# A change to a kernel

A Trainium2 kernel in Tile. Each change is traced through the code before it is run; then its result is given, and at the end why.

## The inputs

From the reference program:

~~~python
kernel_name = 'mk_xattn_ffn_d1_seqx_r4_4fec20'
~~~

The reference program's inputs, by name, type and shape:

~~~text
x: float32 [2, 1024, 256]
ctx_1024: float32 [2, 64, 256]
mask_BxS2_bk0: bool [2, 64]
L0_xattn_ln_x_w: float32 [256]
L0_xattn_ln_x_b: float32 [256]
L0_xattn_ln_l_w: float32 [256]
L0_xattn_ln_l_b: float32 [256]
L0_xattn_Wq: float32 [256, 512]
L0_xattn_Wkv: float32 [256, 1024]
L0_xattn_q_scale: float32 [64]
L0_xattn_k_scale: float32 [64]
L0_xattn_Wo: float32 [512, 256]
L0_xattn_ln_o_w: float32 [256]
L0_xattn_ln_o_b: float32 [256]
L0_ffn_router_w: float32 [256, 16]
L0_ffn_expert_bias: float32 [16]
L0_ffn_shared_w1: float32 [1, 256, 1024]
L0_ffn_shared_w2: float32 [1, 256, 1024]
L0_ffn_shared_w3: float32 [1, 1024, 256]
L0_ffn_routed_w1: float32 [16, 256, 256]
L0_ffn_routed_w2: float32 [16, 256, 256]
L0_ffn_routed_w3: float32 [16, 256, 256]
~~~

## The kernel

This version passes the check below. Parts that the changes do not touch are left out, as marked.

~~~python
from contextlib import ExitStack
from itertools import cycle
import concourse.bass as bass
import concourse.tile as tile
from concourse import mybir
from concourse.masks import make_identity
from concourse._compat import with_exitstack
F32 = mybir.dt.float32
U8 = mybir.dt.uint8
I32 = mybir.dt.int32
AF = mybir.ActivationFunctionType
ALU = mybir.AluOpType
AX = mybir.AxisListType
P = 128
LN_EPS = 1e-5
L2_EPS = 1e-12
SCALE = 8.0
MASKED = 1e30
BIG = 3e38
@with_exitstack
def kernel_body(ctx: ExitStack, tc: tile.TileContext, a: dict, out: bass.AP):
    nc = tc.nc
    x, lat = a["x"], a["ctx_1024"]
    B, S, D = x.shape
    M = lat.shape[1]
    wq, wkv, wo = a["L0_xattn_Wq"], a["L0_xattn_Wkv"], a["L0_xattn_Wo"]
    INNER = wq.shape[1]
    DH = 64
    H = INNER // DH
    NC = D // P
    NI = INNER // P
    NT = S // P
    NK = NT + 1
    KEYS = S + M
    E = a["L0_ffn_router_w"].shape[1]
    RH = a["L0_ffn_routed_w1"].shape[2]
    NS, _, SH = a["L0_ffn_shared_w1"].shape
    NRC = RH // P
    NTT = B * NT
    TB = 512
    HB = TB // 2
    NL = 2 * NTT + E - 1
    NF = 2 * NTT + E // 4
    TG = 2
    GW = TG * P
    NG = NT // TG
    BEHIND = 2
    EARLY = 2
    const = ctx.enter_context(tc.tile_pool(name="const", bufs=1))
    keep = ctx.enter_context(tc.tile_pool(name="keep", bufs=1))
    prob = ctx.enter_context(tc.tile_pool(name="prob", bufs=2))
    PW = 4 * S
    def hand():
        return prob.tile([P, PW], F32, tag="p", name="hand")
    at = ExitStack()
    ac = at.enter_context(tc.tile_pool(name="ac", bufs=1))
    pj = ExitStack()
    pw = pj.enter_context(tc.tile_pool(name="pw", bufs=1, side="right"))
    wkv_sb = pw.tile([P, NC, 2 * INNER], F32, name="wkv_sb")
    wq_sb = pw.tile([P, NC, INNER], F32, name="wq_sb")
    wo_sb = ac.tile([P, NI, D], F32, name="wo_sb")
    rw_sb = const.tile([P, NC, E], F32, name="rw_sb")
    xs = [keep.tile([P, NT, D], F32, name=f"x{b}") for b in range(B)]
    cs = [pw.tile([M, D], F32, name=f"c{b}") for b in range(B)]
    wkv_c = wkv.rearrange("(c p) f -> p c f", p=P)
    def load_x(b, t, n):
        nc.sync.dma_start(
            out=xs[b][:, t : t + n, :], in_=x[b, t * P : (t + n) * P, :].rearrange("(t p) d -> p t d", p=P)
        )
# ... lines 70 to 84 left out
    def column(name):
        t = ac.tile([P, NC], F32, name=f"col_{name}")
        with nc.allow_non_contiguous_dma(reason="a short vector, one element per partition"):
            nc.gpsimd.dma_start(out=t, in_=a[name].rearrange("(c p) -> p c", p=P))
        return t
    def head_column(name):
        t = ac.tile([P, 1], F32, name=f"col_{name}")
        for r in range(P // DH):
            nc.gpsimd.dma_start(
                out=t[r * DH : (r + 1) * DH, :], in_=a[name].rearrange("(d o) -> d o", o=1)
            )
        return t
    def row(pool, name, n):
        t = pool.tile([P, n], F32, name=f"row_{name}")
        nc.gpsimd.dma_start(out=t, in_=a[name].partition_broadcast(P))
        return t
    neghalf = const.tile([P, NT], F32, name="neghalf")
    nc.gpsimd.memset(neghalf, -0.5)
    ident = const.tile([P, P], F32, name="ident")
    make_identity(nc, ident)
    llw, llb = column("L0_xattn_ln_l_w"), column("L0_xattn_ln_l_b")
    zero = ac.tile([P, 1], F32, name="zero")
    nc.gpsimd.memset(zero, 0.0)
    warm = ac.tile([P, 1], F32, name="warm")
    nc.scalar.activation(warm, zero, AF.Identity)
    tri = const.tile([P, P], F32, name="tri")
    ones = const.tile([P, P], F32, name="ones")
    tileno = const.tile([P, NL + 1], F32, name="tileno")
    upto = const.tile([P, NL + 1], F32, name="upto")
    revidx = const.tile([P, E], F32, name="revidx")
    def sorting_constants():
        revidx_i = const.tile([P, E], I32, name="revidx_i")
        nc.gpsimd.iota(revidx_i, pattern=[[-1, E]], base=E, channel_multiplier=0)
        nc.vector.tensor_copy(revidx, revidx_i)
        nc.gpsimd.memset(ones, 1.0)
        nc.gpsimd.affine_select(
            out=tri, in_=ones, pattern=[[1, P]], compare_op=ALU.is_gt, fill=0.0, base=0, channel_multiplier=-1
        )
        tileno_i = const.tile([P, NL + 1], I32, name="tileno_i")
        nc.gpsimd.iota(tileno_i, pattern=[[1, NL + 1]], base=0, channel_multiplier=0)
        nc.vector.tensor_copy(tileno, tileno_i)
        nc.vector.tensor_scalar(out=upto, in0=tileno, scalar1=float(P), scalar2=None, op0=ALU.mult)
    vecs = {}
    def vectors():
        vecs["q"], vecs["k"] = head_column("L0_xattn_q_scale"), head_column("L0_xattn_k_scale")
        vecs["x"] = column("L0_xattn_ln_x_w"), column("L0_xattn_ln_x_b")
    def late_rows():
        vecs["o"] = row(ac, "L0_xattn_ln_o_w", D), row(ac, "L0_xattn_ln_o_b", D)
        vecs["bias"] = row(const, "L0_ffn_expert_bias", E)
        for b in range(B):
            nc.gpsimd.dma_start(out=m32[b], in_=a["mask"][b].partition_broadcast(P))
        nc.gpsimd.memset(mbias[:, M : M + TB], 0.0)
    m32 = [ac.tile([P, M // 4], I32, name=f"m32_{b}") for b in range(B)]
    mbias = ac.tile([P, TB + 2 * M], F32, name="mbias")
    def set_mask(b):
        for o in (0, M + TB):
            nc.vector.tensor_scalar(
                out=mbias[:, o : o + M], in0=m32[b].bitcast(U8), scalar1=1.0, scalar2=MASKED,
                op0=ALU.subtract, op1=ALU.mult,
            )
    dram = ctx.enter_context(tc.tile_pool(name="dram", bufs=1, space=bass.MemoryType.DRAM))
    sorted_y = dram.tile([NF * P, D], F32, name="sorted_y")
    past_y = dram.tile([(NL - NF) * P, D], F32, name="past_y")
    h2 = dram.tile([NTT * P, D], F32, name="h2")
    h2T = dram.tile([NTT * P // HB, P, NC, HB], F32, name="h2T")
    logits = keep.tile([P, NTT, E], F32, name="logits")
    def power(pool, o, v, tag, op, const_, op1=None, const1=None):
        n = o.shape[1]
        t = pool.tile([P, NT], F32, tag=tag, name=tag)[: o.shape[0], :n]
        more = {} if op1 is None else {"op1": op1}
        nc.vector.tensor_scalar(out=t, in0=v, scalar1=const_, scalar2=const1, op0=op, **more)
        nc.gpsimd.tensor_tensor(out=o, in0=t, in1=neghalf[: o.shape[0], :n], op=ALU.pow)
    ANY, LITTLE, TP, PO, HALF, SHARED = "any", "little", "tp", "po", "half", "shared"
    STAT = "stat"
    LATER, FAR, SMALL = "later", "far", "small"
    done = []
    shared = {"parts": 0}
    def load_block(n):
        nc.gpsimd.dma_start(out=shared["hT"][n % 2], in_=h2T[n])
    def expert(n):
        sw12, sw3, gT = shared["sw12"], shared["sw3"], shared["gT"]
# ... lines 166 to 168 left out
        for f in range(SH // P):
# ... lines 170 to 173 left out
            for i in range(2):
                for c in range(NC):
                    nc.tensor.matmul(
                        ph[:, i, :], sw12[:, c, i, f * P : (f + 1) * P], hT[:, c, :],
                        start=(c == 0), stop=(c == NC - 1),
                    )
            sl = shared["sl"][f % 2]
            nc.scalar.activation(sl, ph[:, 0, :], AF.Silu)
            shared["mark"] = nc.vector.tensor_tensor(out=gT[:, f, :], in0=ph[:, 1, :], in1=sl, op=ALU.mult).ins
            shared["parts"] += 1
        for i in range(HB // P):
            yield SHARED
            g = n * HB // P + i
            po = shared["out"]()
            for f in range(SH // P):
                nc.tensor.matmul(
                    po, gT[:, f, i * P : (i + 1) * P], sw3[:, f, :], start=(f == 0), stop=(f == SH // P - 1)
                )
            xt = xs[g // NT][:, g % NT, :]
            shared["mark"] = nc.vector.tensor_tensor(out=xt, in0=po, in1=xt, op=ALU.add).ins
            shared["parts"] += 2
            if "store" in shared:
                shared["store"](g)
            else:
                done.append(g)
    class Pieces:
        def __init__(self, gen):
            self.gen = gen
            self.kind = next(gen, None)
        def run(self):
            self.kind = next(self.gen, None)
    every_kind = (ANY, STAT, LITTLE, TP, PO, HALF, SHARED, LATER, FAR, SMALL)
    def run_one(lanes, kinds=every_kind):
        for lane in lanes:
            while lane and lane[0].kind is None:
                lane.pop(0)
            if lane and lane[0].kind in kinds:
                kind = lane[0].kind
                lane[0].run()
                return kind
        return None
    ordered = {
        mybir.EngineType.PE, mybir.EngineType.DVE, mybir.EngineType.Activation,
        mybir.EngineType.Pool, mybir.EngineType.SP,
    }
    with at:
        wk = at.enter_context(tc.tile_pool(name="wk", bufs=2))
        sm = at.enter_context(tc.tile_pool(name="sm", bufs=4))
        raw_p = at.enter_context(tc.tile_pool(name="raw_p", bufs=2))
        kvp = at.enter_context(tc.tile_pool(name="kvp", bufs=1))
        big = at.enter_context(tc.tile_pool(name="big", bufs=2))
        ps_tp = at.enter_context(tc.tile_pool(name="ps_tp", bufs=2, space=bass.MemoryType.PSUM))
        ps_po = at.enter_context(tc.tile_pool(name="ps_po", bufs=1, space=bass.MemoryType.PSUM))
        NB = 5
        def stats(v, mv):
            st = sm.tile([P, nc.vector.BN_STATS_DIM], F32, tag="st", name="st")[: v.shape[0], :]
            nc.vector.bn_stats(out=st, in_=v)
            nc.vector.bn_aggr(out=mv, in_=st)
        def shift(mv, r):
            less = sm.tile([P, TG], F32, name="less")
            nc.vector.scalar_tensor_tensor(
                out=less, in0=mv[:, :, 0], scalar=-1.0, in1=r, op0=ALU.mult, op1=ALU.mult
            )
            return less
        kc = kvp.tile([P, NI, 2, M], F32, name="kc")
        vc = kvp.tile([P, NI, 2, DH], F32, name="vc")
        def clear():
            nc.gpsimd.memset(kc, 0.0)
            nc.gpsimd.memset(vc, 0.0)
        def transposes_of(n):
            return ps_tp.tile([P, 4, P], F32, tag="tp", name=n)
        def normalized(b, xhT):
            xt, ct = xs[b], cs[b]
            NP = NT // 2
            mv = [sm.tile([P, 2, 2], F32, name=f"mvx{g}", bufs=2) for g in range(NP)]
            r = [sm.tile([P, 2], F32, name=f"rx{g}", bufs=2) for g in range(NP)]
            mvc = sm.tile([P, 2], F32, name="mvc")[:M, :]
            rc = sm.tile([P, 1], F32, name="rc")[:M, :]
            def measured(g):
                stats(xt[:, 2 * g, :], mv[g][:, 0, :])
                if b > 0:
                    yield STAT
                stats(xt[:, 2 * g + 1, :], mv[g][:, 1, :])
                power(sm, r[g], mv[g][:, :, 1], "ve", ALU.mult, 1.0 + LN_EPS, ALU.add, LN_EPS * LN_EPS)
            def context_measured():
                stats(ct, mvc)
                power(sm, rc, mvc[:, 1:2], "ve", ALU.add, LN_EPS)
            yield STAT
            yield from measured(0)
# ... lines 263 to 266 left out
            for g in range(NP):
                yield ANY
                by_act = b > 0 or g > 0
                less = shift(mv[g], r[g]) if by_act else None
                xns = []
                for k in range(2):
                    xn = wk.tile([P, D], F32, tag="hn", name="xn", bufs=4)
                    x_ = xt[:, 2 * g + k, :]
                    if not by_act:
                        nc.vector.tensor_scalar(
                            out=xn, in0=x_, scalar1=mv[g][:, k, 0:1], scalar2=r[g][:, k : k + 1],
                            op0=ALU.subtract, op1=ALU.mult,
                        )
                    else:
                        nc.scalar.activation(
                            xn, x_, AF.Identity, bias=less[:, k : k + 1], scale=r[g][:, k : k + 1]
# ... lines 283 to 286 left out
                for k, xn in enumerate(xns):
                    for c in range(NC):
                        nc.tensor.transpose(pst[:, 2 * c + k, :], xn[:, c * P : (c + 1) * P], ident)
                o = 2 * g * P
                for c in range(NC):
# ... lines 292 to 303 left out
            if b == 0:
                sorting_constants()
            else:
                context_measured()
                yield ANY
            cn = wk.tile([P, D], F32, tag="hn", name="cn", bufs=4)[:M, :]
            nc.vector.tensor_scalar(
                out=cn, in0=ct, scalar1=mvc[:, 0:1], scalar2=rc, op0=ALU.subtract, op1=ALU.mult
            )
            yield TP
            psc = transposes_of("psc")[:, :NC, :M]
            for c in range(NC):
                nc.tensor.transpose(psc[:, c, :], cn[:, c * P : (c + 1) * P], ident[:M, :M])
            for c in range(NC):
                for o in (S, KEYS):
                    nc.scalar.activation(
                        xhT[:, c, o : o + M], psc[:, c, :], AF.Identity,
                        bias=vecs["x"][1][:, c : c + 1], scale=vecs["x"][0][:, c : c + 1],
                    )
        def project(pp, xhT, cols, w, w0):
            for c in range(NC):
                nc.tensor.matmul(
                    pp, xhT[:, c, cols], w[:, c, w0 : w0 + INNER], start=(c == 0), stop=(c == NC - 1)
                )
        def norms(pp, squares):
            n = pp.shape[0]
            sq = squares[:n, :]
            nc.scalar.activation(sq, pp, AF.Square)
            ss = sm.tile([P, H], F32, name="ss")[:n, :]
            nc.vector.tensor_reduce(
                out=ss, in_=sq.rearrange("p (h d) -> p h d", d=DH), axis=AX.X, op=ALU.add
            )
            rn = sm.tile([P, H], F32, name="rn")[:n, :]
            power(sm, rn, ss, "se", ALU.max, L2_EPS * L2_EPS)
            return rn
        def l2_normed(pp, rn, ring):
            n = pp.shape[0]
            nn = next(ring)[:n, :]
            nc.vector.tensor_tensor(
                out=nn.rearrange("p (h d) -> p h d", d=DH),
                in0=pp.rearrange("p (h d) -> p h d", d=DH),
                in1=rn.unsqueeze(2).to_broadcast([n, H, DH]),
                op=ALU.mult,
            )
            return nn
        def transposed(nn):
            n = nn.shape[0]
            pt = transposes_of("pt")[:, :, :n]
            for c in range(NI):
                nc.tensor.transpose(pt[:, c, :], nn[:, c * P : (c + 1) * P], ident[:n, :n])
            return pt
        def project_values(xhT, tv, v, pv):
            project(pv, xhT, slice(tv * P, (tv + 1) * P), wkv_sb, INNER)
            if tv < NT:
                nc.scalar.copy(v[:, tv, :], pv)
            else:
                for r in range(2):
                    rows = slice(r * DH, (r + 1) * DH)
                    nc.scalar.copy(
                        vc[rows, :, r, :],
                        pv[rows, :].rearrange("p (j r d) -> p j r d", r=2, d=DH)[:, :, r, :],
                    )
        def projections(b, xhT, ps_pp, between, before_v):
            kT = kvp.tile([P, NI, S], F32, name="kT")
            qT = kvp.tile([P, NI, S], F32, name="qT")
            v = None
            own = hand()
            squares = own[:, :INNER]
            ring = cycle([own[:, (1 + i) * INNER : (2 + i) * INNER] for i in range(3)])
            def bank(n):
                return ps_pp.tile([P, INNER], F32, tag="pp", name="pp")[:n, :]
            raw, normed = [], []
            def normalize(keep_):
                while len(raw) > keep_:
                    which, t, pp, rn = raw.pop(0)
                    normed.append((which, t, l2_normed(pp, rn, ring)))
            def turn(keep_):
                while len(normed) > keep_:
                    which, t, nn = normed.pop(0)
                    pt = transposed(nn)
                    if t == NT:
                        for r in range(2):
                            rows = slice(r * DH, (r + 1) * DH)
                            nc.vector.tensor_scalar(
                                out=kc[rows, :, r, :], in0=pt[rows, :, :], scalar1=vecs["k"][rows, :],
                                scalar2=None, op0=ALU.mult,
                            )
                    elif which == "k":
                        nc.vector.tensor_scalar(
                            out=kT.rearrange("p j (k t x) -> p j k t x", k=4, t=NT)[:, :, :, t, :],
                            in0=pt.rearrange("p j (k x) -> p j k x", k=4), scalar1=vecs["k"], scalar2=None, op0=ALU.mult,
                        )
                    else:
                        nc.scalar.activation(
                            qT[:, :, t * P : (t + 1) * P], pt, AF.Identity, bias=0.0, scale=vecs["q"]
                        )
            def values_of(tv):
                nonlocal v
                if v is None:
                    v = kvp.tile([P, NT, INNER], F32, name="v")
                project_values(xhT, tv, v, bank(P))
            early = list(range(EARLY))
            for t in range(NK):
                cols = slice(t * P, min((t + 1) * P, KEYS))
                n = cols.stop - cols.start
                for which in ("k", "q") if t < NT else ("k",):
                    pp = bank(n)
                    project(pp, xhT, cols, wkv_sb if which == "k" else wq_sb, 0)
                    raw.append((which, t, pp, norms(pp, squares)))
                    normalize(1)
                    turn(1)
                    before_v(t)
                if b == 0 and early:
                    values_of(early.pop(0))
                between(t)
            normalize(0)
# ... lines 420 to 426 left out
        def attended(b, g, oT, sums):
# ... lines 428 to 430 left out
            ri = sm.tile([P, TG, NI, 2], F32, name="ri", bufs=2)
            nc.vector.reciprocal(ri, sums)
            for i in range(TG):
                rw = wk.tile([P, NI, P], F32, tag="rw", name="rw", bufs=1)
                nc.gpsimd.tensor_copy(
                    rw.rearrange("p j (r d) -> p (j r) d", d=DH),
                    ri[:, i].rearrange("p j r -> p (j r)").unsqueeze(2).to_broadcast([P, H, DH]),
                )
                yield TP if i == 0 else SMALL
                rt = transposes_of("rt")
                for j in range(NI):
                    nc.tensor.transpose(rt[:, j, :], rw[:, j, :], ident)
                rb = wk.tile([P, NI, P], F32, tag="rw", name="rb", bufs=1)
                nc.scalar.copy(rb, rt)
                dst = oT[:, :, i * P : (i + 1) * P]
                nc.gpsimd.tensor_tensor(out=dst, in0=dst, in1=rb, op=ALU.mult)
            nc.gpsimd.tensor_tensor(out=xt, in0=xt, in1=vecs["o"][1].unsqueeze(1).to_broadcast(both), op=ALU.add)
            y = wk.tile(both, F32, tag="rw", name="y", bufs=1)
            mv = sm.tile([P, TG, 2], F32, name="mvo")
            for i in range(TG):
                yield TP
                y_ps = ps_tp.tile([P, TB], F32, tag="tp", name="y_ps")[:, :D]
                for c in range(NI):
                    nc.tensor.matmul(
                        y_ps, oT[:, c, i * P : (i + 1) * P], wo_sb[:, c, :], start=(c == 0), stop=(c == NI - 1),
                    )
                nc.scalar.copy(y[:, i, :], y_ps)
                yield STAT
                stats(y[:, i, :], mv[:, i, :])
            r = sm.tile([P, TG], F32, name="ro")
# ... lines 461 to 463 left out
            for i in range(TG):
                nc.scalar.activation(
                    y[:, i, :], y[:, i, :], AF.Identity, bias=less[:, i : i + 1], scale=r[:, i : i + 1]
                )
            nc.gpsimd.tensor_tensor(out=y, in0=y, in1=vecs["o"][0].unsqueeze(1).to_broadcast(both), op=ALU.mult)
            nc.gpsimd.tensor_tensor(out=xt, in0=xt, in1=y, op=ALU.add)
            yield LATER
            mv2 = sm.tile([P, TG, 2], F32, name="mv2")
# ... lines 472 to 475 left out
            r2 = sm.tile([P, TG], F32, name="r2b")
# ... lines 477 to 480 left out
            for i in range(TG):
                hn = wk.tile([P, D], F32, tag="hn", name="hn", bufs=4)
# ... lines 483 to 488 left out
            for i, hn in enumerate(hns):
                for c in range(NC):
                    nc.tensor.transpose(ph[:, 2 * c + i, :], hn[:, c * P : (c + 1) * P], ident)
            g0 = b * NT + g * TG
            hT = wk.tile([P, NC, GW], F32, tag="hT", name="hT", bufs=1)
            nc.scalar.copy(hT, ph.rearrange("p (c t) k -> p c (t k)", c=NC))
            for i, hn in enumerate(hns):
                nc.gpsimd.dma_start(out=h2[(g0 + i) * P : (g0 + i + 1) * P, :], in_=hn)
            nc.gpsimd.dma_start(out=h2T[g0 // TG], in_=hT)
            yield SMALL
            pr = transposes_of("pr")
            for i in range(TG):
                for c in range(NC):
                    nc.tensor.matmul(
                        pr[:, 0, i * E : (i + 1) * E], hT[:, c, i * P : (i + 1) * P], rw_sb[:, c, :],
                        start=(c == 0), stop=(c == NC - 1),
                    )
            nc.scalar.copy(logits[:, g0 : g0 + TG, :].rearrange("p t e -> p (t e)"), pr[:, 0, : TG * E])
        def attention(b, xhT, kT, qT, v, ps_sc, lanes, after_values):
            steps = [(g, j, i) for g in range(NG) for j in range(NI) for i in range(TG)]
            n = len(steps)
            state = {}
            Q = P // 4
            QW = S // 4
            def scores(u, part):
                g, j, i = steps[u]
                t = g * TG + i
                q = qT[:, j, t * P : (t + 1) * P]
                sc = state["sc", u, part] = ps_sc.tile([P, 2 + part, TB], F32, tag=f"sc{part}", name="sc")
                for r in range(2):
                    rows = slice(r * DH, (r + 1) * DH)
                    half = part if r == 0 else 1 - part
                    nc.tensor.matmul(
                        sc[:, r * (1 + part), :], q[rows, :], kT[rows, j, half * TB : (half + 1) * TB],
                        start=True, stop=True,
                    )
                if part == 1:
                    mid = sc[:, 1, :].rearrange("p (a k) -> p a k", k=M)[:, 0 :: TB // M - 1, :]
                    nc.tensor.matmul(mid, q, kc[:, j, :, :], start=True, stop=True)
            def maxima(u):
                both = state["p", u] = raw_p.tile([P, 2 * (KEYS + M)], F32, tag="raw", name="p")
                nm = state["nm", u] = sm.tile([P, 2, 2], F32, name="nm")
                for part in range(2):
                    sc = state.pop(("sc", u, part)).rearrange("p a k -> p (a k)")
                    for r in range(2):
                        n_ = TB + part * M
                        o = (0 if r == 0 else TB) if part == 0 else (0 if r == 0 else 2 * TB - M)
                        to = r * KEYS + (part * TB if r == 0 else (1 - part) * (TB + M))
                        bias = mbias[:, M - r * M : 2 * M - r * M + TB] if part else zero.to_broadcast([P, n_])
                        nc.vector.tensor_tensor_reduce(
                            out=both[:, to : to + n_], in0=sc[:, o : o + n_], in1=bias,
                            scale=-SCALE, scalar=nm[:, 0, r : r + 1] if part else BIG,
                            op0=ALU.add, op1=ALU.min, accum_out=nm[:, part, r : r + 1],
                        )
            def probs(u):
                g, j, i = steps[u]
                nm = state.pop(("nm", u))
                if i == 0 and j == 0:
                    state["sums", g] = sm.tile([P, TG, NI, 2], F32, name="sums", bufs=3)
                for r in range(2):
                    p = state["p", u][:, r * KEYS : (r + 1) * KEYS]
                    nc.scalar.activation(
                        p, p, AF.Exp, bias=nm[:, 1, r : r + 1], scale=-1.0,
                        accum_out=state["sums", g][:, i, j, r : r + 1],
                    )
            def blocks(u):
                i = steps[u][2]
                if i == 0:
                    state["blocks", u // TG] = hand().rearrange("p (k s e) -> p k s e", k=4, e=QW)
                nc.vector.transpose(
                    state["blocks", u // TG][:, :, 2 * i : 2 * i + 2, :].rearrange("p k r e -> p r k e"),
                    state["p", u].rearrange("p (r y) -> p r y", r=2)[:, :, :S].rearrange(
                        "p r (k e) -> p r k e", k=4
                    ),
                )
            def exchange(w):
                p = state.pop(("blocks", w))
                pT = state["pT", w] = big.tile([P, 4, PW // 4], F32, tag="big", name="pT")
                for d in range(4):
                    for a in (0, 2, 1, 3):
                        k = (a + d) % 4
                        nc.sync.dma_start(
                            out=pT[k * Q : (k + 1) * Q, a, :],
                            in_=p[a * Q : (a + 1) * Q, k, :, :].rearrange("p s e -> p (s e)"),
                        )
            def transpose_context(u):
                i = steps[u][2]
                if i == 0:
                    state["cT", u // TG] = wk.tile([P, GW], F32, tag="cT", name="cT", bufs=3)
                tp = transposes_of("tp")
                nc.tensor.transpose(tp[:, 0, :], state.pop(("p", u))[:, S : S + 2 * M], ident)
                nc.scalar.copy(state["cT", u // TG][:, i * P : (i + 1) * P], tp[:, 0, :])
            def values(w, half):
                g, j = divmod(w, NI)
                pT = state["pT", w]
                if half == 0:
                    state["po"] = ps_po.tile([P, TB], F32, tag="po", name="po")[:, :GW]
                po = state["po"]
                for c in range(0, NK // 2) if half == 0 else range(NK // 2, NK):
                    if c == NT:
                        nc.tensor.matmul(
                            po, vc[:, j, :, :].rearrange("p r d -> p (r d)"), state.pop(("cT", w)),
                            start=False, stop=True,
                        )
                        continue
                    for r in range(2):
                        h = 2 * j + r
                        mine = pT.rearrange("p a (i r c x) -> p r c i a x", i=TG, r=2, c=NT)[:, r, c]
                        nc.tensor.matmul(
                            po[r * DH : (r + 1) * DH, :], v[:, c, h * DH : (h + 1) * DH], mine,
                            start=(c == 0), stop=False,
                        )
                if half == 1:
                    if j == 0:
                        state["oT"] = wk.tile([P, NI, GW], F32, tag="oT", name="oT")
                    nc.scalar.copy(state["oT"][:, j, :], po)
                    del state["pT", w]
                    if j == NI - 1:
                        lanes[0].append(Pieces(attended(b, g, state.pop("oT"), state.pop(("sums", g)))))
            last = n // TG - 1
            late = list(range(EARLY, NT))
            set_mask(b)
            for part in range(2):
                scores(0, part)
            maxima(0)
            probs(0)
            for part in range(2):
                scores(1, part)
            for u in range(n):
                w, i = divmod(u, TG)
# ... lines 619 to 629 left out
                elif late and i == 0:
                    project_values(xhT, late.pop(0), v, ps_po.tile([P, TB], F32, tag="po", name="po"))
                if u + 2 < n:
                    scores(u + 2, 1)
                if w >= 2:
                    kind = run_one(lanes[:1], (LITTLE, ANY, STAT, LATER, SMALL))
                    if kind == SMALL:
                        run_one(lanes[:1], (LITTLE,))
                    run_one(lanes[1:2], (ANY, HALF) if kind == STAT else (ANY, STAT, HALF))
                elif late:
                    project_values(xhT, late.pop(0), v, transposes_of("pv").rearrange("p c k -> p (c k)"))
                if u == 2 * TG - 1:
                    loads = after_values()
                if i == TG - 1:
                    exchange(w)
                    if w >= 2:
                        next(loads, None)
            def rest():
                for w in (last - 1, last):
                    for half in range(2):
                        yield PO if w < last or half else FAR
                        values(w, half)
            assert not late
            lanes[0].insert(0, Pieces(rest()))
        def load_shared(sw12, sw3):
            for i, n in enumerate(("w1", "w2")):
                for c in range(NC):
                    yield
                    nc.gpsimd.dma_start(
                        out=sw12[:, c, i, :], in_=a[f"L0_ffn_shared_{n}"][0, c * P : (c + 1) * P, :]
                    )
            for f in range(0, SH // P, 2):
                yield
                nc.gpsimd.dma_start(
                    out=sw3[:, f : f + 2, :],
                    in_=a["L0_ffn_shared_w3"][0, f * P : (f + 2) * P, :].rearrange("(c p) f -> p c f", p=P),
                )
        with tc.manual_schedule(engines=ordered):
            lanes = [[], [], []]
            def is_far():
                left = [p for p in lanes[0] if p.kind is not None]
                return left and left[0].kind == FAR
            for b in range(B):
                if b == 0:
                    xhT = pw.tile([P, NC, KEYS + M], F32, name="xhT")
# ... lines 675 to 680 left out
                with tc.tile_pool(name="ps_pp", bufs=NB, space=bass.MemoryType.PSUM, reuse_waits="tile") as ps_pp:
                    pause = [0]
                    def unhurried(lanes_):
                        if pause[0]:
                            pause[0] -= 1
                            return
                        kind = run_one(lanes_, every_kind)
                        left = [p for p in lanes_[0] if p.kind is not None]
                        if kind == LITTLE or left and left[0].kind == LATER or kind == TP and left and left[0].kind == SMALL:
                            pause[0] = 2
                    def between(t):
                        while b == 0 and run_one(lanes[1:2], every_kind) and lanes[1][0].kind not in (TP, None):
                            pass
                        if b > 0 and not is_far():
                            unhurried(lanes[:1])
                    def before_v(t):
                        if b > 0 and (t >= BEHIND or not is_far()):
                            unhurried(lanes[:1])
# ... lines 699 to 701 left out
                def after_values():
                    if b + 1 < B:
                        following.append(pw.tile([P, NC, KEYS + M], F32, name="xhT"))
                        lanes[1].append(Pieces(normalized(b + 1, following[0])))
                        return iter(())
                    pj.close()
                    sw = ctx.enter_context(tc.tile_pool(name="sw", bufs=1, side="right", reuse_waits="tile"))
                    sw12 = sw.tile([P, NC, 2, SH], F32, name="sw12")
                    sw3 = sw.tile([P, SH // P, D], F32, name="sw3")
                    shared.update(sw12=sw12, sw3=sw3)
                    return load_shared(sw12, sw3)
                following = []
                with tc.tile_pool(name="ps_sc", bufs=1, space=bass.MemoryType.PSUM, reuse_waits="tile") as ps_sc:
                    attention(b, xhT, kT, qT, v, ps_sc, lanes, after_values)
                xhT = following[0] if following else None
                while run_one(lanes[1:2], every_kind):
                    pass
            with tc.tile_pool(name="ps_sh", bufs=1, space=bass.MemoryType.PSUM, reuse_waits="tile") as ps_sh:
                shared["hidden"] = lambda f: ps_sh.tile([P, 2, HB], F32, tag="ph", name="ph", bufs=3)
                shared["out"] = lambda: ps_sh.tile([P, D], F32, tag="po2", name="po2", bufs=2)
# ... lines 722 to 730 left out
                for _ in range(2):
                    run_one(lanes[:1])
                while True:
                    for _ in range(5 if is_far() else 1):
                        run_one(lanes[2:])
                    kind = run_one(lanes[:1])
# ... lines 737 to 740 left out
    with ExitStack() as ff:
        rp = ff.enter_context(tc.tile_pool(name="rp", bufs=1, reuse_waits="tile"))
        xp = ff.enter_context(tc.tile_pool(name="xp", bufs=3, reuse_waits="tile"))
        yp = ff.enter_context(tc.tile_pool(name="yp", bufs=3, reuse_waits="tile"))
        wr = ff.enter_context(tc.tile_pool(name="wr", bufs=1, reuse_waits="tile"))
        ps_h = ff.enter_context(tc.tile_pool(name="ps_h", bufs=2, space=bass.MemoryType.PSUM, reuse_waits="tile"))
        ps_o = ff.enter_context(tc.tile_pool(name="ps_o", bufs=2, space=bass.MemoryType.PSUM, reuse_waits="tile"))
        ps_t = ff.enter_context(tc.tile_pool(name="ps_t", bufs=2, space=bass.MemoryType.PSUM, reuse_waits="tile"))
        rw12 = wr.tile([P, NC, E, 2, RH], F32, name="rw12")
        rw3 = wr.tile([P, NRC, E, D], F32, name="rw3")
        landed = mybir.DependencyInfo(mybir.DependencyClass.Sync, mybir.DependencyReason.DATA)
        def load_experts():
            last = None
            for e0 in range(0, E, E // 2):
                es = slice(e0, e0 + E // 2)
                for c in range(NC):
                    rows = slice(c * P, (c + 1) * P)
                    for dst, n in ((rw12[:, c, es, 0, :], "w1"), (rw12[:, c, es, 1, :], "w2"), (rw3[:, c, es, :], "w3")):
                        yield
                        ins = nc.sync.dma_start(
                            out=dst, in_=a[f"L0_ffn_routed_{n}"][es, rows, :].rearrange("e p f -> p e f")
                        ).ins
                        if last is not None:
                            tc.add_manual_dep(ins, last.name, landed, reason="one at a time")
                        last = ins
        every = [P, NTT, E]
        def small(shape, name, dtype=F32, tag=""):
            return rp.tile(shape, dtype, name=name, tag=tag or name)
        route = {}
        def routing():
            yield ANY
            score = logits
            nc.vector.tensor_scalar(
                out=score, in0=score, scalar1=-1.0, scalar2=87.0, op0=ALU.mult, op1=ALU.min
            )
            nc.scalar.activation(score, score, AF.Exp)
            yield ANY
            nc.vector.tensor_scalar(out=score, in0=score, scalar1=1.0, scalar2=None, op0=ALU.add)
            nc.vector.reciprocal(score, score)
            sel = small(every, "sel", tag="t0")
            nc.vector.tensor_tensor(
                out=sel, in0=score, in1=vecs["bias"].unsqueeze(1).to_broadcast(every), op=ALU.add
            )
            best = small([P, NTT], "best")
            hot = [small(every, f"hot{k}") for k in range(2)]
            for k in range(2):
# ... lines 787 to 791 left out
                nc.vector.tensor_tensor(
                    out=hot[k], in0=hot[k], in1=revidx.unsqueeze(1).to_broadcast(every), op=ALU.mult
                )
                yield ANY
# ... lines 796 to 799 left out
                if k == 0:
                    nc.vector.scalar_tensor_tensor(
                        out=sel, in0=hot[0], scalar=-BIG, in1=sel, op0=ALU.mult, op1=ALU.add
                    )
            both = small(every, "both", tag="t1")
# ... lines 805 to 808 left out
            total = ps_t.tile(every, F32, tag="pt", name="total")
            nc.tensor.matmul(total.rearrange("p g e -> p (g e)"), ones, flat, start=True, stop=True)
            before = ps_t.tile(every, F32, tag="pt", name="before")
            nc.tensor.matmul(before.rearrange("p g e -> p (g e)"), tri, flat, start=True, stop=True)
            cum = [small(every, f"cum{i}") for i in range(2)]
            nc.vector.tensor_copy(cum[0], total)
# ... lines 815 to 835 left out
            tiles = small([P, E], "tiles")
# ... lines 837 to 851 left out
            nc.vector.tensor_tensor(out=first, in0=ends, in1=tiles, op=ALU.subtract)
            nc.vector.tensor_scalar(out=first, in0=first, scalar1=float(P), scalar2=None, op0=ALU.mult)
            nc.vector.tensor_tensor(
                out=row_, in0=row_, in1=first.unsqueeze(1).to_broadcast(every), op=ALU.add
            )
            rows, where = [], []
            for k in range(2):
                yield ANY
                picked = small(every, "picked", tag="t1")
                nc.vector.tensor_tensor(out=picked, in0=hot[k], in1=row_, op=ALU.mult)
                r = small([P, NTT], f"rows{k}")
                nc.vector.tensor_reduce(out=r, in_=picked, axis=AX.X, op=ALU.add)
                cut = small([P, NTT], "cut")
                nc.vector.tensor_scalar(out=cut, in0=r, scalar1=float(NF * P - 1), scalar2=None, op0=ALU.min)
                ri = small([P, NTT], f"rows_i{k}", I32)
                nc.vector.tensor_copy(ri, cut)
                rows.append(ri)
                where.append(r)
            route["rows"] = rows
            yield ANY
            past = small([1, NL, E], "past")
# ... lines 873 to 879 left out
            nc.vector.tensor_scalar(
                out=expert, in0=expert, scalar1=float(E - 1), scalar2=None, op0=ALU.min
            )
            expert_i = small([1, NL], "expert_i", I32)
# ... lines 884 to 905 left out
        GH = NTT // 2
        def tokens_of_rows(where):
            def part(n, *shape):
                nonlocal o
                o += n
                t = work[:, o - n : o]
                return t.rearrange("p (g n) -> p g n", g=GH) if not shape else t.rearrange(
                    "p (g i n) -> p g i n", g=GH, i=2
                )
            found = ps_t.tile([P, 2, NL], F32, tag="pt", name="found")
            def products(k, h, place, token):
                for g in range(GH):
                    nc.tensor.matmul(
                        found.rearrange("p i n -> p (i n)"), place[:, g, :],
                        token[:, g, :, :].rearrange("p i n -> p (i n)"),
                        start=(k == h == g == 0), stop=(k == h == 1 and g == GH - 1),
                    )
# ... lines 923 to 976 left out
        LEAD = 5
        fetched = {}
        def fetch(j):
            fetched[j] = xp.tile([P, D], F32, name="xr", bufs=LEAD + 1)
            nc.gpsimd.indirect_dma_start(
                out=fetched[j], out_offset=None, in_=h2[:, :],
                in_offset=bass.IndirectOffsetOnAxis(ap=route["tokens"][:, j : j + 1], axis=0),
            )
        def paced(ins):
            tc.add_manual_dep(ins, shared["mark"].name, landed, reason="its pace")
            return ins
        def routed(expert_i, tiles, dst):
            j0, j1 = tiles.start, tiles.stop
            xT, hid, gTs, es = {}, {}, {}, {}
            def enter(j):
                if j + LEAD < j1:
                    fetch(j + LEAD)
                xr = fetched.pop(j)
                pt = ps_t.tile([P, NC, P], F32, tag="pt", name="ptx")
                for c in range(NC):
                    nc.tensor.transpose(pt[:, c, :], xr[:, c * P : (c + 1) * P], ident)
                xT[j] = xp.tile([P, NC, P], F32, name="xT")
                nc.scalar.copy(xT[j], pt)
            def first(j):
# ... lines 1001 to 1008 left out
                ph = ps_h.tile([P, 2, RH], F32, tag=f"ph{j % 2}", name="phr")
# ... lines 1010 to 1016 left out
                sl = xp.tile([P, RH], F32, name="slr")
                nc.scalar.activation(sl, ph[:, 0, :], AF.Silu)
                hid[j] = xp.tile([P, RH], F32, name="hid")
                nc.vector.tensor_tensor(out=hid[j], in0=ph[:, 1, :], in1=sl, op=ALU.mult)
            def turn(j):
                pt = ps_t.tile([P, NRC, P], F32, tag="pt", name="ptg")
                for f in range(NRC):
                    nc.tensor.transpose(pt[:, f, :], hid[j][:, f * P : (f + 1) * P], ident)
                gTs[j] = xp.tile([P, NRC, P], F32, name="gTr")
                nc.vector.tensor_copy(gTs[j], pt)
            def second(j):
                po = ps_o.tile([P, D], F32, tag="po", name="por")
                w = rw3.rearrange("p c e d -> p c (e d)")
                for f in range(NRC):
                    nc.tensor.matmul(
                        po, gTs[j][:, f, :], w[:, f, bass.ds(es[j] * D, D)],
                        start=(f == 0), stop=(f == NRC - 1),
                    )
                y = yp.tile([P, D], F32, name="y")
                nc.scalar.copy(y, po)
                nc.scalar.dma_start(out=dst[(j - j0) * P : (j - j0 + 1) * P, :], in_=y)
# ... lines 1038 to 1046 left out
        def what_is_past():
# ... lines 1048 to 1050 left out
            for k in range(2):
# ... lines 1052 to 1058 left out
                for g in range(NTT):
                    y = yp.tile([P, D], F32, name="y")
# ... lines 1061 to 1070 left out
        def gathers():
            rows, gate = route["rows"], route["gate"]
            LATE = 5
# ... lines 1074 to 1093 left out
        def store(g):
            halves[g] = halves.get(g, 0) + 1
            if halves[g] < 2:
                return
            nc.sync.dma_start(
                out=out[g // NT, (g % NT) * P : (g % NT + 1) * P, :], in_=xs[g // NT][:, g % NT, :]
            )
# ... lines 1101 to 1103 left out
        RATE = 1.2
        LANDING = 2
        with tc.manual_schedule(engines=ordered - {mybir.EngineType.Pool}):
            shared["hidden"] = lambda f: ps_h.tile([P, 2, HB], F32, tag=f"ph{f % 2}", name="ph")
            shared["out"] = lambda: ps_o.tile([P, D], F32, tag="po", name="po2")
# ... lines 1109 to 1117 left out
            def next_shared():
                before = shared["parts"]
                run_one(lanes[2:])
                return shared["parts"] - before
# ... lines 1122 to 1150 left out
_INS = [
# ... lines 1152 to 1159 left out
def kernel(**inputs):
# ... lines 1161 to 1167 left out
    for name in _INS:
# ... lines 1169 to 1172 left out
        args[name] = nc.dram_tensor(
# ... lines 1174 to 1176 left out
    out = nc.dram_tensor("out_0_dram", arrays["in_x_dram"].shape, F32, kind="ExternalOutput").ap()
# ... lines 1178 to 1182 left out
~~~

## The check

Each version is built for the chip and then run in the instruction-level simulator with its race detector on. The run must end, and the outputs must be finite and agree with the reference within bounds. A version can fail by a data race, a semaphore race, a deadlock, NaN or inf, wrong values, a read of memory that it has not written, or a refusal by the build. The simulator fills memory that was never written with NaN and refuses most reads of bytes that still belong to an earlier tile. Tile gives a tile its slot at its first write; tiles of one tag take their slots in the order in which the code first writes them, while other ready work may be reordered; a deadlock over slots is found when the kernel is built.

## Change 1, to the kernel above

~~~diff
--- before.py
+++ after.py
@@ -235,10 +235,9 @@
                 out=less, in0=mv[:, :, 0], scalar=-1.0, in1=r, op0=ALU.mult, op1=ALU.mult
             )
             return less
-        kc = kvp.tile([P, NI, 2, M], F32, name="kc")
+        kc = kvp.tile([P, NI, M], F32, name="kc")
         vc = kvp.tile([P, NI, 2, DH], F32, name="vc")
         def clear():
-            nc.gpsimd.memset(kc, 0.0)
             nc.gpsimd.memset(vc, 0.0)
         def transposes_of(n):
             return ps_tp.tile([P, 4, P], F32, tag="tp", name=n)
@@ -382,12 +381,7 @@
                     which, t, nn = normed.pop(0)
                     pt = transposed(nn)
                     if t == NT:
-                        for r in range(2):
-                            rows = slice(r * DH, (r + 1) * DH)
-                            nc.vector.tensor_scalar(
-                                out=kc[rows, :, r, :], in0=pt[rows, :, :], scalar1=vecs["k"][rows, :],
-                                scalar2=None, op0=ALU.mult,
-                            )
+                        nc.vector.tensor_scalar(out=kc, in0=pt[:, :, :M], scalar1=vecs["k"], scalar2=None, op0=ALU.mult)
                     elif which == "k":
                         nc.vector.tensor_scalar(
                             out=kT.rearrange("p j (k t x) -> p j k t x", k=4, t=NT)[:, :, :, t, :],
@@ -515,16 +509,25 @@
                 t = g * TG + i
                 q = qT[:, j, t * P : (t + 1) * P]
                 sc = state["sc", u, part] = ps_sc.tile([P, 2 + part, TB], F32, tag=f"sc{part}", name="sc")
-                for r in range(2):
+                def latents(r):
                     rows = slice(r * DH, (r + 1) * DH)
                     half = part if r == 0 else 1 - part
                     nc.tensor.matmul(
                         sc[:, r * (1 + part), :], q[rows, :], kT[rows, j, half * TB : (half + 1) * TB],
                         start=True, stop=True,
                     )
-                if part == 1:
-                    mid = sc[:, 1, :].rearrange("p (a k) -> p a k", k=M)[:, 0 :: TB // M - 1, :]
-                    nc.tensor.matmul(mid, q, kc[:, j, :, :], start=True, stop=True)
+                def context(r):
+                    rows = slice(r * DH, (r + 1) * DH)
+                    o = r * (TB - M)
+                    nc.tensor.matmul(sc[:, 1, o : o + M], q[rows, :], kc[rows, j, :], start=True, stop=True)
+                if part == 0:
+                    latents(0)
+                    latents(1)
+                else:
+                    context(0)
+                    latents(1)
+                    latents(0)
+                    context(1)
             def maxima(u):
                 both = state["p", u] = raw_p.tile([P, 2 * (KEYS + M)], F32, tag="raw", name="p")
                 nm = state["nm", u] = sm.tile([P, 2, 2], F32, name="nm")
@@ -586,10 +589,9 @@
                 po = state["po"]
                 for c in range(0, NK // 2) if half == 0 else range(NK // 2, NK):
                     if c == NT:
-                        nc.tensor.matmul(
-                            po, vc[:, j, :, :].rearrange("p r d -> p (r d)"), state.pop(("cT", w)),
-                            start=False, stop=True,
-                        )
+                        cT = state.pop(("cT", w))
+                        for r in range(2):
+                            nc.tensor.matmul(po[r * DH : (r + 1) * DH, :], vc[:, j, r, :], cT, start=False, stop=True)
                         continue
                     for r in range(2):
                         h = 2 * j + r
~~~

### Trace

1. The diff, hunk by hunk.
- Hunk 1: `kc` shrinks from `[P, NI, 2, M]` to `[P, NI, M]` in pool `kvp`; `nc.gpsimd.memset(kc, 0.0)` leaves `clear`.
- Hunk 2: in `turn`, two half-partition `tensor_scalar` writes of `kc` become one over all 128 partitions, reading PSUM tile `pt` (tag `tp`).
- Hunk 3: in `scores`, the single 128-row context matmul into `sc[:, 1, :]` becomes two 64-row matmuls, `context(0)` and `context(1)`; part 1 is ordered context(0), latents(1), latents(0), context(1). Touches tags `sc0`, `sc1`, `qT`, `kT`, `kc`.
- Hunk 4: in `values`, the closing matmul into `po` becomes two, one per 64-partition half, each with `stop=True`.

2. Sizes. A transpose of `[:, S : S + 2 * M]` fills `tp[:, 0, :]` of 128 partitions, so M = 64. `kT` is read as two halves of TB = 512, so S = 1024, NT = 8, NK = 9, KEYS = 1088. `pt` has 4 slots and `project_values` gets a 512-wide bank, so INNER = 512, NI = 4. `sc1` is `[128, 3, 512]` fp32: three banks, `sc[:, a, :]` being bank a. No PSUM tile changes size and SBUF use falls.

3. Is `kc` fully written before its first read, now that the memset is gone? At t = NT, `cols = slice(1024, 1088)`, n = 64, so `pt = transposes_of("pt")[:, :, :n]` is `[128, 4, 64]`, all four slots written by the loop `for c in range(NI)`. The new line writes `out=kc`, shape `[128, 4, 64]`, every element. `vecs["k"]` is filled on both partition halves by `head_column`. One PSUM tensor input and an SBUF pointer scalar on VectorE is a legal form. The slot now comes at this write, and `kc` has a name of its own in `kvp`, so no earlier tile holds it. The removed memset carried only a write-after-write edge to the old writes. For b = 1 the rewrite follows batch 0's `context` reads as a tracked write-after-read between TensorE and VectorE. The lines after `normalize(0)` and the call of `clear` are left out.

4. Do the scores keep their values? Old: `kc[rows r, j, r, :]` held head 2j+r's keys with zeros elsewhere, and `mid` took blocks 0 and 7 of 64 columns (step 512 // 64 − 1 = 7), columns 0:64 and 448:512. New: `o = r * (TB - M)` gives 0 and 448. `context(r)` contracts rows r·64..r·64+63 of `q` with the same rows of `kc`, which is the same sum without the zero terms. `maxima` for part 1 reads flat columns 0:576 for r = 0 (bank 0 and bank 1 columns 0:64) and 960:1536 for r = 1 (bank 1 columns 448:512 and bank 2). Both ranges are written.

5. Does the second `start=True` into bank 1 harm the first result? The Trainium skill, "PSUM — Partial Sum Buffer", says the flag clears the written-bits of the bank, not the data. Neither matmul is accumulated onto later, and VectorE reads columns 0:64 as data. The values survive.

6. Row tiles and banks in part 1, by hand for u = 0 (g = 0, j = 0, t = 0):
- context(0): rows 0:64, bank 1, columns 0:64, partitions 0..127.
- latents(1): rows 64:128, half = 0, `sc[:, 2, :]`, bank 2.
- latents(0): rows 0:64, half = 1, `sc[:, 0, :]`, bank 0.
- context(1): rows 64:128, bank 1, columns 448:512, partitions 0..127.
Every u up to n − 1 = 31 repeats this pattern with other j and t. Bank 1 is now written by two different row tiles, on all four quadrants. In the old code it had one writer, spanning all 128 rows.

7. Is that pair ordered? The same skill page quotes that different row tiles cannot access one PSUM bank at the same time and that software must synchronise them, and reports a collision measured for two such writes into one bank and quadrant; disjoint columns do not help, as the guard is by bank and quadrant. Both writes go to one tile, `sc`, and both are TensorE instructions, for which Tile gives queue order only. The diff adds no `add_manual_dep` and no wait between context(0) and context(1).

8. Do the two matmuls in between separate them? The Trainium skill, "TensorE: Matmul & The Clock Gate", states that matmuls start and end in program order, and that ones on different row groups run concurrently. Context(0) and latents(1) use different row groups and may overlap. Latents(0) shares rows 0:64 with context(0), so on the array it follows context(0)'s stream, and context(1) shares rows 64:128 with latents(1) and follows its 512 columns. By timing, context(0)'s 64 columns would very likely be done long before context(1) starts, which explains the chosen order. That is an argument from array occupancy: in-order start does not say that context(0) has completed its PSUM write when context(1) begins, and no semaphore says so either. Whether the detector credits intervening same-row-tile matmuls as an ordering, the Trainium skill does not say. On the printed lines the pair is unsynchronised.

9. Neighbours across calls. Part 0 writes bank 0 from rows 0:64 and bank 1 from rows 64:128 of tile `sc0`, distinct banks. With `bufs=1`, the next `sc1` reuses the same banks: context(0) of step u+1 writes bank 1 after context(1) of step u, but it waits for the slot's release, which depends on `maxima`'s VectorE reads, which wait on the earlier matmuls. That pair is ordered through semaphores. Part of the loop that calls `scores` is left out.

10. Hunk 4. `vc[:, j, r, :]` is `[128, 64]`, `cT` is `[128, 256]`, output `po[r*64 : (r+1)*64, :]` is `[64, 256]`. These are the column halves of the old `p (r d)` operand, so the sums are equal; `vc` keeps its memset for the zero blocks. Bits: at c = 0, r = 0 starts quadrants 0–1 and r = 1 starts quadrants 2–3, so each half accumulates with `start=False` onto set bits and gets its own `stop=True`. Both use all 128 rows and differ only by column tile, which may share a bank on disjoint partitions. `cT` is popped once, outside the loop over r.

11. Weighing. Shapes, values, first writes and accumulation flags all close, so NaN, stale reads and wrong values have no source. The open place is bank 1 of `sc1`, written by row tile 0:64 and row tile 64:128 with only queue order between them, first met at `scores(0, 1)` of batch 0. The forecast is a PSUM bank conflict reported as a data race. A pass remains possible if the two latents matmuls are counted as separating the pair; a refusal at build of the same pair is a smaller possibility.

Verdict before the run: it fails with a data race (chance of passing: 36 in 100).

### Result

The version failed with a data race.

~~~text
PsumBankConflict: PSUM bank conflict (core 0): PE WRITE(sc_608) and the earlier PE WRITE(sc_608) both use PSUM bank 6, partitions 0-31, and nothing orders them: the earlier instruction is PE instruction #129 and engine PE is only synchronized with PE instructions through #126. PSUM collision: two Tensor Engine matmuls from different row tiles (stationary operands at SBUF partitions 0 and 64, tiling mode 64x128) write the same PSUM bank quadrant (partitions 0-127 and 0-127) without ordering. The PE array runs different row tiles of one tiling mode concurrently; on trn2 this is NRT error 1004 (PSUM_COLLISION) at 4 or more fp32 columns per matmul and silently wrong sums at 1-2 columns.
Prior Instruction I-609 :  PE Matmult wait:S[DVE_49]>=92 out=[dt.float32@sc_608_set+512:[[1536, 128], [1, 64]]] in=[dt.float32@kc_145_set:[[256, 64], [1, 64]], dt.float32@qT_234_set:[[4096, 64], [1, 128]]] start_tensor_calc=True stop_tensor_calc=True tile_size=(64, 128) tile_position=(0, 0) 
Current Instruction I-612 :  PE Matmult out=[dt.float32@sc_608_set+960:[[1536, 128], [1, 64]]] in=[dt.float32@kc_145_set+16384:[[256, 64], [1, 64]], dt.float32@qT_234_set+262144:[[4096, 64], [1, 128]]] start_tensor_calc=True stop_tensor_calc=True tile_size=(64, 128) tile_position=(64, 0)  update:S[PE_49]+=4
~~~

## Trying a fix

Steps 6 and 7 found this fault. PE instruction #129 (`I-609`) is `context(0)` at offset 512 of `sc_608`; `I-612` is `context(1)` at 960, both in PSUM bank 6. The named PE synchronization reaches only #126. A repair must order the second write after the first's completion.

~~~diff
--- before.py
+++ after.py
@@ -528,5 +528,5 @@
                     latents(1)
                     latents(0)
-                    context(1)
+                    state["context", u] = context
             def maxima(u):
                 both = state["p", u] = raw_p.tile([P, 2 * (KEYS + M)], F32, tag="raw", name="p")
@@ -538,4 +538,6 @@
                         o = (0 if r == 0 else TB) if part == 0 else (0 if r == 0 else 2 * TB - M)
                         to = r * KEYS + (part * TB if r == 0 else (1 - part) * (TB + M))
+                        if part and r:
+                            state.pop(("context", u))(1)
                         bias = mbias[:, M - r * M : 2 * M - r * M + TB] if part else zero.to_broadcast([P, n_])
                         nc.vector.tensor_tensor_reduce(
~~~

The first head's part 1 reduction reads bank 1 after `context(0)`; `context(1)` now follows that read, so waits through VectorE order the two matmuls. The second reduction then waits for `context(1)`. Every new wait points to earlier code, and no bank is added. The risk is that columns 0:64 and 448:512 are disjoint, so the order rests on Tile's tracking by bank. That tracking serializes different engines within one tensor, so a pass is likely. Chance of passing: 85 in 100.

The patched version passed the check.

The pass confirms that placing `context(1)` after the first head's part 1 reduction closes the reported race; it was not run on a chip. The patch cures the fault with more order than the pair needs: `context(1)`, and TensorE work queued behind it, also wait for VectorE's reductions, so that overlap is given up. All of change 1's hunks stay, except that `context(1)` is issued later. The try's "must" is too strict: separate banks for the two writes would also meet the rule. Inside the loop the call of `maxima` is on left-out lines, so the remark that every new wait points to earlier code rests partly on lines that are not printed.

## Why change 1 failed

The rule is in the Trainium skill, "PSUM — Partial Sum Buffer": different row tiles may not write one bank at once, and software must order them. Before the change, `nc.tensor.matmul(mid, q, kc[:, j, :, :], ...)` was one 128-row matmul and the only writer of that bank. The 64-row latents matmuls are safe because `sc[:, r * (1 + part), :]` puts each row tile in its own bank.

On a chip an overlap raises error 1004. Whether the pair overlaps with two 512-column matmuls between them is not run.

The trace in hindsight. Step 7 decided it, and step 6's table of banks and row tiles holds. The result settles step 8's doubt: the checker does not credit the two intervening latents matmuls. Step 3 is false in one remark: the removed memset did not carry "only a write-after-write edge", because it also supplied the zero blocks that the old 128-row matmul read. Its conclusion stands, since the new matmuls read no such block. The patched version keeps the single write of `kc`, the half-row context matmuls and the split `po` matmuls, so its pass supports steps 3, 4 and 10 together. Step 3 and step 9 rested partly on left-out lines.

To carry over. When matmuls use different row tiles, as after a 128-row matmul is split into 64-row ones, list the PSUM bank and quadrants each writes: two row tiles of one tiling mode may not land in one bank and quadrant without an ordering. Disjoint columns do not supply it, and here the check did not accept the two 64-row matmuls issued in between. A tracked read by another engine, placed between the two writes, can supply the ordering.
